# A change to a kernel

A Trainium2 kernel in raw Bass for eight cores. Each change is traced through the code before it is run; then its result is given, and at the end why.

## The inputs

From the reference program:

~~~python
kernel_name = 'mk_seq_postln_d1_jaxref_1024_d004fa'
def setup_inputs(seed: int = 0):
    np.random.seed(seed)
    _w = jnp.asarray
    def _L0_attn_setup():
        import jax, jax.numpy as jnp
        import numpy as np
        B, S, D, H, A = (2, 2048, 1024, 16, 64)
        INIT_STD = 0.02
        key = jax.random.key(seed)
        ks = jax.random.split(key, 5)
        return {'residual': jax.random.normal(ks[0], (B, S, D), dtype=jnp.float32), 'Wq': jax.random.normal(ks[1], (H, D, A), dtype=jnp.float32) * INIT_STD, 'Wk': jax.random.normal(ks[2], (H, D, A), dtype=jnp.float32) * INIT_STD, 'Wv': jax.random.normal(ks[3], (H, D, A), dtype=jnp.float32) * INIT_STD, 'Wo': jax.random.normal(ks[4], (H, A, D), dtype=jnp.float32) * INIT_STD, 'bq': jnp.zeros((H, A), dtype=jnp.float32), 'bk': jnp.zeros((H, A), dtype=jnp.float32), 'bv': jnp.zeros((H, A), dtype=jnp.float32), 'bo': jnp.zeros((D,), dtype=jnp.float32)}
    _L0_attn_in = _L0_attn_setup()
    def _L0_ffn_setup():
        import jax, jax.numpy as jnp
        import numpy as np
        B, S, H, F, E = (2, 2048, 1024, 4096, 8)
        key = jax.random.key(seed)
        ks = jax.random.split(key, 4)
        x = jax.random.normal(ks[0], (B, S, H), dtype=jnp.float32)
        w_router = jax.random.normal(ks[1], (H, E), dtype=jnp.float32) * 0.02
        w1 = jax.random.normal(ks[2], (E, H, F), dtype=jnp.float32) * 0.02
        b1 = jnp.zeros((E, F), dtype=jnp.float32)
        w2 = jax.random.normal(ks[3], (E, F, H), dtype=jnp.float32) * 0.02
        b2 = jnp.zeros((E, H), dtype=jnp.float32)
        return {'x': x, 'w_router': w_router, 'w1': w1, 'b1': b1, 'w2': w2, 'b2': b2}
    _L0_ffn_in = _L0_ffn_setup()
    _d = {
        "L0_attn_residual": _L0_attn_in["residual"],
        "L0_attn_Wq": _L0_attn_in["Wq"],
        "L0_attn_Wk": _L0_attn_in["Wk"],
        "L0_attn_Wv": _L0_attn_in["Wv"],
        "L0_attn_Wo": _L0_attn_in["Wo"],
        "L0_attn_bq": _L0_attn_in["bq"],
        "L0_attn_bk": _L0_attn_in["bk"],
        "L0_attn_bv": _L0_attn_in["bv"],
        "L0_attn_bo": _L0_attn_in["bo"],
        "L0_ffn_w_router": _L0_ffn_in["w_router"],
        "L0_ffn_w1": _L0_ffn_in["w1"],
        "L0_ffn_b1": _L0_ffn_in["b1"],
        "L0_ffn_w2": _L0_ffn_in["w2"],
        "L0_ffn_b2": _L0_ffn_in["b2"],
    }
    _x0 = _d["L0_attn_residual"]
    _d["L0_attn_residual"] = jax.random.normal(jax.random.fold_in(jax.random.key(seed), 1), (8, 2048, 1024), dtype=_x0.dtype)
    del _x0
    return _d
~~~

## The kernel

This version passes the check below. Parts that the changes do not touch are left out, as marked.

~~~python
import numpy as np
import itertools
from contextlib import ExitStack
import concourse.bass as bass
import concourse.mybir as mybir
from concourse.bass_utils import run_bass_kernel_spmd
F32 = mybir.dt.float32
BF16 = mybir.dt.bfloat16
I32 = mybir.dt.int32
U32 = mybir.dt.uint32
AF = mybir.ActivationFunctionType
ALU = mybir.AluOpType
AX = mybir.AxisListType
S, Dm, NH, HA, FF, EX = 2048, 1024, 16, 64, 4096, 8
KB = 1024
BIG = -1.0e9
RING, NB = 5, 16
NPASS = 23
DOWN = list(range(16, 23)) + list(range(16))
LAP = 9
GROUPS = [(g, c) for g in range(4) for c in range(8)]
STEPS = [(gi, d) for gi, (g, c) in enumerate(GROUPS) for d in range(2 * (g + 1))]
NX = len(STEPS)
FIRST = [STEPS.index((gi, 0)) for gi in range(32)]
LAST = [FIRST[gi] + 2 * (GROUPS[gi][0] + 1) - 1 for gi in range(32)]
PIECES = []
M_AT = [0] * 32
for _gi, (_g, _c) in enumerate(GROUPS):
    for _t in range(4):
        for _pc in range(_g + 1):
            PIECES.append(("S", _gi, _t, _pc))
            if _t == 0 and _pc == 0 and _gi > 0:
                M_AT[_gi - 1] = len(PIECES)
                PIECES.append(("M", _gi - 1, 0, 0))
M_AT[31] = len(PIECES)
PIECES.append(("M", 31, 0, 0))
NQ = len(PIECES)
def piece_times():
    due = [0] * NQ
    q = 0
    for gi in range(32):
        while q <= M_AT[gi]:
            due[q] = FIRST[gi] - 2
            q += 1
    at, used, x = [0] * NQ, {}, NX
    for q in range(NQ - 1, -1, -1):
        x = min(x, due[q])
        while x >= -1 and used.get(x, 0) >= (3 if x % 4 == 0 else 2):
            x -= 1
        used[x] = used.get(x, 0) + 1
        at[q] = max(x, -2)
    return at
PIECE_AT = piece_times()
EARLY = [q for q in range(NQ) if PIECE_AT[q] == -2]
BY_STEP = {x: [q for q in range(NQ) if PIECE_AT[q] == x] for x in range(-1, NX)}
EARLY_AFTER = [[q for i, q in enumerate(EARLY) if i * 24 // len(EARLY) == j] for j in range(24)]
NMR = 4
def first_key(x):
    return 2 * x
def build_nc():
    nc = bass.Bass("TRN2", target_bir_lowering=False)
    x_h = nc.dram_tensor("x", [S, Dm], F32, kind="ExternalInput")
    wq_h = nc.dram_tensor("wq", [NH, Dm, HA], F32, kind="ExternalInput")
    wk_h = nc.dram_tensor("wk", [NH, Dm, HA], F32, kind="ExternalInput")
    wv_h = nc.dram_tensor("wv", [NH, Dm, HA], F32, kind="ExternalInput")
    wo_h = nc.dram_tensor("wo", [NH, HA, Dm], F32, kind="ExternalInput")
    bq_h = nc.dram_tensor("bq", [NH, HA], F32, kind="ExternalInput")
    bk_h = nc.dram_tensor("bk", [NH, HA], F32, kind="ExternalInput")
    bv_h = nc.dram_tensor("bv", [NH, HA], F32, kind="ExternalInput")
    bo_h = nc.dram_tensor("bo", [1, Dm], F32, kind="ExternalInput")
    wr_h = nc.dram_tensor("wr", [Dm, EX], F32, kind="ExternalInput")
    w1_h = nc.dram_tensor("w1", [EX, Dm, FF], F32, kind="ExternalInput")
    b1_h = nc.dram_tensor("b1", [EX, FF], F32, kind="ExternalInput")
    w2_h = nc.dram_tensor("w2", [EX, FF, Dm], F32, kind="ExternalInput")
    b2_h = nc.dram_tensor("b2", [EX, Dm], F32, kind="ExternalInput")
    out_h = nc.dram_tensor("out", [S, Dm], F32, kind="ExternalOutput")
    x1_h = nc.dram_tensor("x1d", [S, Dm], F32, kind="Internal")
    x1b_h = nc.dram_tensor("x1bd", [S, Dm], BF16, kind="Internal")
    bhl_h = nc.dram_tensor("bhl", [40, FF + Dm], BF16, kind="Internal")
    ctx = ExitStack()
    AR_BYTES = 212800
    ar = ctx.enter_context(nc.sbuf_tensor("arena", [128, AR_BYTES], mybir.dt.uint8))
    ps = ctx.enter_context(nc.psum_tensor("ps", [128, 8, 512], F32))
    def V(off, dtype, *dims):
        n = int(np.prod(dims)) * mybir.dt.size(dtype)
        assert off % 32 == 0 and off + n <= AR_BYTES, (off, n)
        ap = ar[:, off:off + n].bitcast(dtype)
        if len(dims) > 1:
            names = " ".join(f"d{i}" for i in range(len(dims)))
            kw = {f"d{i}": dims[i] for i in range(len(dims) - 1)}
            ap = ap.rearrange(f"p ({names}) -> p {names}", **kw)
        return ap
    top = [0]
    def take(dtype, *dims):
        off = top[0]
        n = int(np.prod(dims)) * mybir.dt.size(dtype)
        top[0] = off + (n + 31) // 32 * 32
        return V(off, dtype, *dims)
    identb, epsb = take(BF16, 128), take(F32, 1)
    bnst, mv, rstd, nmb, lnv = (take(F32, 2, 12), take(F32, 2, 2), take(F32, 2), take(F32, 2),
                                take(F32, 2))
    idx_i, cnt_i = take(I32, 16), take(I32, 24)
    mA, mB, sel = take(F32, 16), take(F32, 8), take(BF16, 32)
    b1c, b2r = take(BF16, 2, 256), take(BF16, 1024)
    ACC = (top[0] + 63) // 64 * 64
    XTS = ACC + 64 * KB
    G = XTS + 32 * KB
    XBO = G + 80 * KB
    HTO = XBO + 14 * KB
    assert HTO + 13312 <= AR_BYTES, HTO + 13312
    R1, R2, R3, R4, R5, R6 = G + 48 * KB, XTS, ACC, ACC + 32 * KB, G, HTO
    top[0] = XBO
    identf, upper, iota128 = take(F32, 128), take(BF16, 128), take(F32, 128)
# ... lines 114 to 122 left out
    XGO = top[0]
# ... lines 124 to 127 left out
    QT, KT, ZT = V(R1, BF16, 8, 2048), V(R2, BF16, 8, 2048), V(R1, BF16, 8, 2048)
    Vt = V(R3, BF16, 16, 1024)
    XT = V(R4, BF16, 4, 8, 512)
    bst = V(R4 + 24 * KB, F32, 2, 128)
    Wq_in, Wk_in = V(R3, BF16, 16, 8, 64), V(R3 + 16 * KB, BF16, 16, 8, 64)
    Wq, Wk = V(R5, BF16, 8, 16, 64), V(R5 + 16 * KB, BF16, 8, 16, 64)
    Wv = V(R5 + 32 * KB, BF16, 16, 8, 64)
    xst, xb = V(R6, F32, 2, 1024), V(R6 + 8 * KB, BF16, 2, 1024)
    PT = V(R4, BF16, 4, 2, 512)
    lnb, zc = V(R4 + 8 * KB, F32, 2, 512), V(R4 + 12 * KB, F32, 2, 512)
    xr = V(R4 + 16 * KB, F32, 4, 1024)
    b_f, b_hl = V(G, F32, 5120), V(G + 20 * KB, BF16, 5120)
    Wo = V(G + 32 * KB, BF16, 8, 1024)
    x1T, x1b = V(R2, BF16, 2, 8, 128), V(R2 + 4 * KB, BF16, 3, 1024)
    bo_row = b2r
    oh_lo, rv, hi_eq = V(R4, F32, 16, 128), V(R4 + 8 * KB, F32, 16, 3, 16), V(R4 + 11 * KB, F32, 16, 16)
    top[0] = R4 + 12 * KB
    Lg, dl, ex, eqm, rkm, t1 = [take(F32, 16, 8) for _ in range(6)]
    lmax, idx8, ssum, wgt, rank, start, pos, lof, hif = [take(F32, 16) for _ in range(9)]
    Pi, loi, hii = [take(I32, 16) for _ in range(3)]
    assert top[0] <= R4 + 16 * KB
    nE, excl, incl = V(HTO, F32, 8), V(HTO + 32, F32, 8), V(HTO + 64, F32, 8)
    t64 = V(HTO + 128, F32, 8, 8)
    cmpA, cmpB, cmpM = V(HTO + 512, F32, 16, 8), V(HTO + 1024, F32, 8, 16), V(HTO + 1536, F32, 7, 16)
    eid, wg, eqA, wB = [V(HTO + 2048 + 64 * i, F32, 16) for i in range(4)]
    eP, te = V(HTO + 2304, F32, 24), V(HTO + 2400, F32, 8)
    acc = V(ACC, F32, 16, 1024)
    accf = V(ACC, F32, 16 * 1024)
    XTs, XTf, XB = V(XTS, BF16, 16, 8, 128), V(XTS, BF16, 16 * 1024), V(XBO, BF16, 7, 8, 128)
    arb = V(0, BF16, AR_BYTES // 2)
    W1g = [V(G + 16 * KB * i, BF16, 8, 4, 256) for i in range(RING)]
    W2g = [V(G + 16 * KB * i, BF16, 8, 1024) for i in range(RING)]
    HT, hs = V(HTO, BF16, NPASS, 2, 128), V(HTO + 46 * 256, BF16, 3, 256)
    xg = [V(XGO + i * 2 * KB, BF16, 1024) for i in range(4)]
    x_t = x_h.ap().rearrange("(n p) d -> n p d", p=128)
    x1_t = x1_h.ap().rearrange("(n p) d -> n p d", p=128)
    x1b_t = x1b_h.ap().rearrange("(n p) d -> n p d", p=128)
    w_qkv = [h.ap().rearrange("h (p j) a -> p h (j a)", p=128) for h in (wq_h, wk_h, wv_h)]
    wo_p = wo_h.ap().rearrange("h a d -> (h a) d").rearrange("(c p) d -> p c d", p=128)
    wr_p = wr_h.ap().rearrange("(c p) e -> p c e", p=128)
    bq_p = bq_h.ap().rearrange("(g y) a -> g (y a)", g=8)
    bk_p = bk_h.ap().rearrange("(g y) a -> g (y a)", g=8)
    bv_p = bv_h.ap().rearrange("h a -> (h a)").partition_broadcast(128)
    w1_p = w1_h.ap().rearrange("e (dc p) f -> dc p e f", p=128)
    w2_p = w2_h.ap().rearrange("e (fc p) d -> p e fc d", p=128)
    psb = [ps[:, b, :].bitcast(BF16) for b in range(8)]
    def piece(n):
        b, k = divmod(n, 4)
        if k < 2:
            return [(W1g[n % RING][:, :, i, :], w1_p[4 * k + i][:, :, b * 256:(b + 1) * 256])
                    for i in range(4)]
        return [(W2g[n % RING], w2_p[:, :, 2 * b + k - 2, :])]
    def loaded(n):
        return s_w[n % RING], 16 * sum(4 if m % 4 < 2 else 1 for m in range(n % RING, n + 1, RING))
    def sem(name):
        return nc.alloc_semaphore(name=name)
    s_k0, s_idb, s_kset, s_kst = sem("ident_set"), sem("identb"), sem("consts_set"), sem("consts")
    s_xin = [sem("x_in0"), sem("x_in1")]
    s_xcast, s_xtr, s_xev = sem("x_cast"), sem("x_tr"), sem("x_tr_ev")
    s_bin, s_btr, s_bev = sem("bias_in"), sem("bias_tr"), sem("bias_ev")
    s_wqin = [sem(f"wq_in{i}") for i in range(4)]
    s_wkin = [sem(f"wk_in{i}") for i in range(4)]
    s_wvin = sem("wv_in")
# ... lines 191 to 196 left out
    s_rx = [sem(f"rx_in{i}") for i in range(4)]
    s_omm, s_oadd, s_bn, s_agg = sem("o_mm"), sem("o_add"), sem("bn"), sem("bn_agg")
    s_lnv, s_rstd, s_nmb, s_x1, s_x1b = (sem("ln_var"), sem("rstd"), sem("shift"), sem("x1"),
                                         sem("x1_bf"))
    s_x1st = [sem(f"x1_st{i}") for i in range(4)]
    s_x1bst = [sem(f"x1b_st{i}") for i in range(3)]
    s_x1tr, s_x1tev, s_lmm = sem("x1_tr"), sem("x1_tr_ev"), sem("logit_mm")
    s_rt, s_rexp, s_rk, s_pm = sem("route"), sem("route_exp"), sem("rank_mm"), sem("perm_mm")
    s_idx, s_cnt = sem("slot_rows"), sem("pass_counts")
    s_w = [sem(f"w_in{i}") for i in range(RING)]
    s_bl, s_bk, s_bst, s_bdone = sem("b_in"), sem("b_split"), sem("b_st"), sem("b_clear")
    s_b1, s_b2 = [sem("b1_in0"), sem("b1_in1")], sem("b2_in")
    s_xg = [sem(f"xg_in{i}") for i in range(4)]
    s_acc = [sem(f"acc_in{i}") for i in range(4)]
    s_sel, s_rxt, s_rxev, s_xbc = sem("pass_tables"), sem("row_tr"), sem("row_tr_ev"), sem("xb_copy")
    s_u, s_hs, s_t, s_ht = sem("up_mm"), sem("up_ev"), sem("h_tr"), sem("h_tr_ev")
    s_d, s_add = sem("down_mm"), sem("down_add")
    s_ybn, s_yagg, s_ylnv, s_yrstd, s_ynmb, s_ynrm = (sem("y_bn"), sem("y_agg"), sem("y_lnv"),
                                                      sem("y_rstd"), sem("y_shift"), sem("y_norm"))
    s_out = sem("out_st")
    qkv_jobs = 24
    x_before = {0: 0, 6: 1, 12: 2, 18: 3}
    with nc.Block() as blk:
        @blk.gpsimd
        def _(g):
# ... lines 222 to 290 left out
            for p0 in (0, 32):
                g.dma_start(b_f[p0:p0 + 8, 0:FF], b1_h[:, :]).then_inc(s_bl, 16)
                g.dma_start(b_f[p0:p0 + 8, FF:FF + Dm], b2_h[:, :]).then_inc(s_bl, 16)
            g.wait_ge(s_bl, 64)
            g.tensor_copy(b_hl[0:64, :], b_f[0:64, :]).then_inc(s_bk, 1)
            g.wait_ge(s_bk, 1)
            g.tensor_sub(b_hl[32:64, :], b_f[32:64, :], b_hl[32:64, :]).then_inc(s_bk, 1)
            g.wait_ge(s_bk, 2)
            g.dma_start(bhl_h[:, :], b_hl[0:40, :]).then_inc(s_bst, 16)
            g.wait_ge(s_bst, 16)
            def weights(n):
                for dst, src in piece(n):
                    g.dma_start(dst, src).then_inc(s_w[n % RING], 16)
            weights(0)
            weights(1)
            g.wait_ge(s_omm, 16)
            for n in range(2, 5):
                weights(n)
            last_token = g.to_reg(S - 1)
            for i in range(3):
                g.wait_ge(s_x1bst[i], 16 * len(range(i, 16, 3)))
            g.wait_ge(s_idx, 1)
            for t in range(16):
                if t >= 4:
                    g.wait_ge(s_rxt, t - 3)
                g.indirect_dma_start(
                    xg[t % 4], None, x1b_h[:, :],
                    bass.IndirectOffsetOnAxis(ap=idx_i[:, t:t + 1].bitcast(U32), axis=0),
                    bounds_check=last_token, oob_is_err=False).then_inc(s_xg[t % 4], 16)
            for i in range(4):
                g.wait_ge(s_x1st[i], 64)
            g.wait_ge(s_sel, 1)
            for t in range(16):
                g.indirect_dma_start(
                    acc[:, t, :], None, x1_h[:, :],
                    bass.IndirectOffsetOnAxis(ap=idx_i[:, t:t + 1].bitcast(U32), axis=0),
                    bounds_check=last_token, oob_is_err=False).then_inc(s_acc[t // 4], 16)
            for n in range(5, 4 * NB):
                b, k = divmod(n - RING, 4)
                g.wait_ge(s_u if k < 2 else s_d, NPASS * (b + 1))
                weights(n)
            for t in range(16):
                g.wait_ge(s_ynrm, t + 1)
                g.indirect_dma_start(
                    out_h[:, :],
                    bass.IndirectOffsetOnAxis(ap=idx_i[:, t:t + 1].bitcast(U32), axis=0),
                    acc[:, t, :], None,
                    bounds_check=last_token, oob_is_err=False).then_inc(s_out, 16)
            g.wait_ge(s_out, 256)
        @blk.sync
        def _(s):
            s.dma_start(xst[:, 0, :], x_t[0]).then_inc(s_xin[0], 16)
            s.dma_start(xst[:, 1, :], x_t[1]).then_inc(s_xin[1], 16)
            s.dma_start(bst[0:8, 0, :], bq_p).then_inc(s_bin, 16)
            s.dma_start(bst[0:8, 1, :], bk_p).then_inc(s_bin, 16)
            for k in range(2, 16):
                s.wait_ge(s_xcast, k - 1)
                s.dma_start(xst[:, k % 2, :], x_t[k]).then_inc(s_xin[k % 2], 16)
            s.wait_ge(s_qk, 64)
            s.wait_ge(s_v, 32)
            for k in range(4):
                s.dma_start(xr[:, k, :], x_t[k]).then_inc(s_rx[k], 16)
            for k in range(16):
                s.wait_ge(s_x1, k + 1)
                s.dma_start(x1_t[k], xr[:, k % 4, :]).then_inc(s_x1st[k % 4], 16)
                s.wait_ge(s_x1b, k + 1)
                s.dma_start(x1b_t[k], x1b[:, k % 3, :]).then_inc(s_x1bst[k % 3], 16)
                if k >= 2 and k + 2 < 16:
                    s.wait_ge(s_x1st[(k - 2) % 4], 16 * ((k - 2) // 4 + 1))
                    s.dma_start(xr[:, (k + 2) % 4, :], x_t[k + 2]).then_inc(s_rx[(k + 2) % 4], 16)
            s.wait_ge(s_bst, 16)
            s.wait_ge(s_omm, 16)
            s.dma_start(b2r[0:40, :], bhl_h[:, FF:FF + Dm]).then_inc(s_b2, 16)
            for b in range(NB):
                if b >= 2:
                    s.wait_ge(s_u, NPASS * (b - 1))
                s.dma_start(b1c[0:40, b % 2, :], bhl_h[:, b * 256:(b + 1) * 256]
                            ).then_inc(s_b1[b % 2], 16)
        @blk.tensor
        def _(t):
            def x_transposes(k):
                t.wait_ge(s_xcast, k + 1)
                if k >= 2:
                    t.wait_ge(s_xev, k - 1)
                for j in range(8):
                    mm = t.transpose(psb[k % 2][:, j * 128:(j + 1) * 128],
                                     xb[:, k % 2, j * 128:(j + 1) * 128], identb[:, :])
                mm.then_inc(s_xtr, 1)
            def score_piece(q):
                kind, gi, tq, pc = PIECES[q]
                g, c = GROUPS[gi]
                t.wait_ge(s_s1free, q)
                if kind == "M":
                    if gi >= 8:
                        t.wait_ge(s_mfin, 4 * (gi - 8) + 4)
# ... lines 386 to 388 left out
                    mm.then_inc(s_s1, 1)
                    return
                lo = pc * 512
                hi = min(lo + 512, (4 * g + tq + 1) * 128)
# ... lines 393 to 399 left out
                if pc == g:
                    for m in range(2):
                        for hh in range(2):
                            p0 = 64 * hh
                            mm = t.matmul(ps[:, hh, w - 128 + 64 * m:w - 64 + 64 * m],
                                          maskQ[p0:p0 + 64, m, :], eye64[p0:p0 + 64, :],
                                          start=False, stop=(m == 1), tile_position=(p0, 0))
                mm.then_inc(s_s1, 1)
            def scores(x):
# ... lines 409 to 468 left out
            for tg in range(4):
                for j in range(qkv_jobs):
# ... lines 471 to 474 left out
                    if j < 16:
                        n, c = 16 * tg + j, j // 2
                        W = Wk if j % 2 else Wq
                        if tg == 0 and c % 2 == 0:
                            t.wait_ge(s_wkc if j % 2 else s_wqc, c // 2 + 1)
                        if n >= 4:
                            t.wait_ge(s_qkev, n - 3)
# ... lines 482 to 517 left out
            for k in range(19):
# ... lines 519 to 541 left out
                if k >= 3:
                    i = k - 3
                    t.wait_ge(s_x1tev, i + 1)
                    if i == 0:
                        t.wait_ge(s_zcp, 32)
                    for dc in range(8):
                        mm = t.matmul(ps[:, 6, i * 8:(i + 1) * 8], x1T[:, i % 2, dc, :],
                                      wr_bf[:, dc, :], start=(dc == 0), stop=(dc == 7))
                    mm.then_inc(s_lmm, 1)
            t.wait_ge(s_rt, 6)
            t.wait_ge(s_ln, 32)
            t.matmul(ps[:, 7, 0:136], upper[:, :], ohb[:, :, :].rearrange("p t e -> p (t e)"),
                     start=True, stop=False)
            for i in range(16):
                mm = t.matmul(ps[:, 7, (i + 1) * 8:136].rearrange("p (t e) -> p t e", e=8),
                              ones[:, :], ohb[:, i:i + 1, :].to_broadcast([128, 16 - i, 8]),
                              start=False, stop=(i == 15))
            mm.then_inc(s_rk, 1)
            t.wait_ge(s_rt, 27)
            for i in range(16):
                mm = t.matmul(ps[:, 5, 0:48], oh_lo[:, i, :],
                              rv[:, i, :, :].rearrange("p a b -> p (a b)"),
                              start=(i == 0), stop=(i == 15))
            mm.then_inc(s_pm, 1)
            t.wait_ge(s_cnt, 1)
            first = [t.alloc_register(name=f"expert{i}") for i in range(16)]
            for i in range(16):
                t.reg_load(first[i], cnt_i[0:1, i:i + 1])
            uses = itertools.count()
            def by_expert(out, lhsT, tile, offset, n, begin, end):
                with t.register(f"at{next(uses)}") as r:
                    t.reg_add(r, first[tile], G // 2 + offset)
                    v = bass.RuntimeValue.of_register_unchecked(r, min_val=0, max_val=G // 2 + 39 * KB)
                    cols = arb[:, bass.ds(v, n)]
                    twice = t.lower_val(cols.offset * 2)
                    place = bass.RegisterHandle(t.lower_ap(cols).regref, mybir.EngineType.PE)
                    mm = t.matmul(out, lhsT, cols, start=begin, stop=end)
                    t.free_register(twice)
                    t.free_register(place)
                return mm
            def rows_transposed(i):
                t.wait_ge(s_xg[i % 4], 16 * (i // 4 + 1))
                if i >= 2:
                    t.wait_ge(s_rxev, i - 1)
                for j in range(8):
                    mm = t.transpose(psb[6 + i % 2][:, j * 128:(j + 1) * 128],
                                     xg[i % 4][:, j * 128:(j + 1) * 128], identb[:, :])
                mm.then_inc(s_rxt, 1)
            def up(b, k):
                n = NPASS * b + k
                if k == 0:
                    for m in (4 * b, 4 * b + 1):
                        t.wait_ge(*loaded(m))
                    t.wait_ge(s_b1[b % 2], 16 * (b // 2 + 1))
                if n >= 2:
                    t.wait_ge(s_hs, n - 1)
                if b == 0 and k < 16:
                    t.wait_ge(s_rxev, k + 1)
                if b == 0 and k >= 16:
                    t.wait_ge(s_xbc, k - 15)
                for dc in range(8):
                    place = (4 * b + dc // 4) % RING
                    if k < 16:
                        by_expert(ps[:, n % 2, 0:256], XTs[:, k, dc, :], k,
                                  place * 8 * KB + (dc % 4) * 256, 256, dc == 0, False)
                    else:
                        t.matmul(ps[:, n % 2, 0:256], XB[:, k - 16, dc, :],
                                 W1g[place][:, k - 15, dc % 4, :], start=(dc == 0), stop=False)
                t.matmul(ps[:, n % 2, 0:256], sel[0:40, k:k + 1].to_broadcast([40, 128]),
                         b1c[0:40, b % 2, :], start=False, stop=True).then_inc(s_u, 1)
            def hidden_transposed(b, k):
                n = NPASS * b + k
                t.wait_ge(s_hs, n + 1)
                if n >= 2:
                    t.wait_ge(s_ht, n - 1)
                for i in range(2):
                    mm = t.transpose(psb[2 + n % 2][:, i * 128:(i + 1) * 128],
                                     hs[:, n % 3, i * 128:(i + 1) * 128], identb[:, :])
                mm.then_inc(s_t, 1)
            def down(b, j):
                k, m = DOWN[j], NPASS * b + j
                if j == 0:
                    for w in (4 * b + 2, 4 * b + 3):
                        t.wait_ge(*loaded(w))
                    if b == 0:
                        t.wait_ge(s_rxev, 16)
                        t.wait_ge(s_b2, 16)
                t.wait_ge(s_ht, NPASS * b + k + 1)
                if m >= 2:
                    t.wait_ge(s_add, m - 1)
                for i in range(2):
                    place = (4 * b + 2 + i) % RING
                    for half in range(2):
                        out = ps[:, 4 + 2 * (m % 2) + half, :]
                        end = b > 0 and i == 1
                        if k < 16:
                            mm = by_expert(out, HT[:, k, i, :], k, place * 8 * KB + half * 512, 512,
                                           i == 0, end)
                        else:
                            mm = t.matmul(out, HT[:, k, i, :],
                                          W2g[place][:, k - 15, half * 512:(half + 1) * 512],
                                          start=(i == 0), stop=end)
                if b == 0:
                    for half in range(2):
                        mm = t.matmul(ps[:, 4 + 2 * (m % 2) + half, :],
                                      sel[0:40, k:k + 1].to_broadcast([40, 128]),
                                      b2r[0:40, half * 512:(half + 1) * 512],
                                      start=False, stop=True)
                mm.then_inc(s_d, 1)
            t.wait_ge(s_pm, 1)
            t.wait_ge(s_sel, 1)
            rows_transposed(0)
            rows_transposed(1)
            for b in range(NB):
                for k in range(NPASS):
                    up(b, k)
                    if b == 0 and k + 2 < 16:
                        rows_transposed(k + 2)
                    if k > 0:
                        hidden_transposed(b, k - 1)
                    if b > 0 and k < LAP:
                        down(b - 1, NPASS - LAP + k)
                hidden_transposed(b, NPASS - 1)
                for j in range(NPASS - LAP if b < NB - 1 else NPASS):
                    down(b, j)
        @blk.vector
        def _(v):
            def x_cast(k):
                v.wait_ge(s_xin[k % 2], 16 * (k // 2 + 1))
                if k >= 2:
                    v.wait_ge(s_xtr, k - 1)
                v.tensor_copy(xb[:, k % 2, :].rearrange("p (j q) -> p j q", j=8),
                              xst[:, k % 2, :].rearrange("p (q j) -> p j q", j=8)
                              ).then_inc(s_xcast, 1)
            def piece_max(q):
                kind, gi, tq, pc = PIECES[q]
                g, c = GROUPS[gi]
                v.wait_ge(s_s1, q + 1)
                if kind == "M":
                    if gi >= NMR:
                        v.wait_ge(s_s2, 2 * (LAST[gi - NMR] + 1))
# ... lines 683 to 696 left out
            def z_copy(gi):
                v.wait_ge(s_av, 2 * (LAST[gi] + 1))
                if gi >= 2:
                    v.wait_ge(s_zt, gi - 1)
                v.tensor_copy(zc[:, gi % 2, :], ps[:, 6, :]).then_inc(s_zcp, 1)
            def z_out(gi):
                g, c = GROUPS[gi]
                v.wait_ge(s_zcp, gi + 1)
                v.wait_ge(s_rec, gi + 1)
                v.tensor_mul(ZT[:, c, g * 512:(g + 1) * 512], zc[:, gi % 2, :],
                             lnb[:, gi % 2, :]).then_inc(s_zt, 1)
# ... lines 708 to 738 left out
            for k in range(18):
# ... lines 740 to 745 left out
                if 1 <= k < 17:
                    i = k - 1
                    v.wait_ge(s_rstd, i + 1)
                    v.scalar_tensor_tensor(nmb[:, i % 2:i % 2 + 1], mv[:, i % 2, 0:1], -1.0,
                                           rstd[:, i % 2:i % 2 + 1], ALU.mult,
                                           ALU.mult).then_inc(s_nmb, 1)
                if k < 16:
                    v.wait_ge(s_oadd, k + 1)
                    for half in range(2):
                        v.bn_stats(bnst[:, k % 2, 6 * half:6 * half + 6],
                                   xr[:, k % 4, half * 512:(half + 1) * 512]).then_inc(s_bn, 1)
                    v.wait_ge(s_bn, 2 * k + 2)
                    if k >= 2:
# ... lines 759 to 776 left out
            v.wait_ge(s_rt, 3)
            v.scalar_tensor_tensor(eqm, dl, 0.0, e_bc, ALU.is_equal, ALU.mult).then_inc(s_rt, 1)
            v.wait_ge(s_rt, 4)
            v.tensor_reduce(idx8[:, :], eqm, AX.X, ALU.min).then_inc(s_rt, 1)
# ... lines 781 to 808 left out
            v.wait_ge(s_rt, 18)
            v.tensor_scalar(loi[:, :], Pi[:, :], 127, None, ALU.bitwise_and).then_inc(s_rt, 1)
            v.tensor_scalar(hii[:, :], Pi[:, :], 7, None, ALU.arith_shift_right).then_inc(s_rt, 1)
            v.wait_ge(s_rt, 20)
            v.tensor_copy(lof[:, :], loi[:, :]).then_inc(s_rt, 1)
# ... lines 814 to 826 left out
            v.scalar_tensor_tensor(rv[:, :, 2, :],
                                   idx8[:, :].unsqueeze(2).to_broadcast([128, 16, 16]), 8.0, hi_eq,
                                   ALU.add, ALU.mult).then_inc(s_rt, 1)
            v.tensor_tensor(cmpA, incl[:, :].unsqueeze(1).to_broadcast([128, 16, 8]),
                            t128[:, :].unsqueeze(2).to_broadcast([128, 16, 8]),
                            ALU.is_le).then_inc(s_rt, 1)
            v.tensor_tensor(cmpB, excl[:, :].unsqueeze(2).to_broadcast([128, 8, 16]),
                            t128[:, :].unsqueeze(1).to_broadcast([128, 8, 16]),
                            ALU.is_ge).then_inc(s_rt, 1)
            v.tensor_copy(eP[:, 16:23], e0[:, 1:8]).then_inc(s_rt, 1)
            v.wait_ge(s_rt, 29)
            v.reduce_sum(eP[:, 0:16], cmpA, AX.X).then_inc(s_rt, 1)
            v.reduce_sum(te[:, :], cmpB, AX.X).then_inc(s_rt, 1)
            v.wait_ge(s_pm, 1)
            v.tensor_copy(idx_i[:, :], ps[:, 5, 0:16]).then_inc(s_idx, 1)
            v.tensor_copy(wg[:, :], ps[:, 5, 16:32]).then_inc(s_rt, 1)
            v.tensor_copy(eid[:, :], ps[:, 5, 32:48]).then_inc(s_rt, 1)
            v.wait_ge(s_rt, 32)
            v.tensor_scalar(cnt_i[:, 0:16], eP[:, 0:16], 1024.0, None, ALU.mult).then_inc(s_rt, 1)
            v.tensor_scalar(cnt_i[:, 16:24], te[:, :], -1.0, 1024.0, ALU.add, ALU.mult
                            ).then_inc(s_rt, 1)
            v.wait_ge(s_rt, 36)
            v.tensor_scalar(sel[0:40, 0:23], eP[0:40, 0:23], rowid[0:40, 0:1], None,
                            ALU.is_equal).then_inc(s_cnt, 1)
            v.tensor_tensor(eqA[:, :], eid[:, :], eP[:, 0:16], ALU.is_equal).then_inc(s_rt, 1)
            v.tensor_tensor(cmpM, eid[:, :].unsqueeze(1).to_broadcast([128, 7, 16]),
                            e0[:, 1:8].unsqueeze(2).to_broadcast([128, 7, 16]),
                            ALU.is_equal).then_inc(s_rt, 1)
# ... lines 855 to 863 left out
            v.wait_ge(s_cnt, 1)
            begins = [v.alloc_register(name=f"tile{i}") for i in range(7)]
            for i in range(7):
                v.reg_load(begins[i], cnt_i[0:1, 17 + i:18 + i])
            at = [bass.RuntimeValue.of_register_unchecked(r, min_val=0, max_val=15 * KB)
                  for r in begins]
            for i in range(16):
                v.wait_ge(s_rxt, i + 1)
                v.tensor_copy(XTs[:, i, :, :], psb[6 + i % 2].rearrange("p (j q) -> p j q", j=8)
                              ).then_inc(s_rxev, 1)
            v.wait_ge(s_rxev, 16)
            for i in range(7):
                v.tensor_copy(XB[:, i, :, :].rearrange("p j q -> p (j q)"),
                              XTf[:, bass.ds(at[i], KB)]).then_inc(s_xbc, 1)
            def add(b, j):
                k, m = DOWN[j], NPASS * b + j
                v.wait_ge(s_d, m + 1)
                if j <= 7 and m > 0:
                    v.wait_ge(s_add, m)
                rows = acc[:, k, :] if k < 16 else accf[:, bass.ds(at[k - 16], KB)]
                weight = mA[:, k:k + 1] if k < 16 else mB[:, k - 16:k - 15]
                v.scalar_tensor_tensor(
                    rows, ps[:, 4 + 2 * (m % 2):6 + 2 * (m % 2), :].rearrange("p a b -> p (a b)"),
                    weight, rows, ALU.mult, ALU.add).then_inc(s_add, 1)
            def stats(i):
                v.wait_ge(s_add, NPASS * (NB - 1) + 8 + i)
                for half in range(2):
                    v.bn_stats(bnst[:, i % 2, 6 * half:6 * half + 6],
                               acc[:, i, half * 512:(half + 1) * 512]).then_inc(s_ybn, 1)
                v.wait_ge(s_ybn, 2 * i + 2)
                v.bn_aggr(mv[:, i % 2, :], bnst[:, i % 2, :]).then_inc(s_yagg, 1)
            def shift(i):
                v.wait_ge(s_yrstd, i + 1)
                if i >= 2:
                    v.wait_ge(s_ynrm, i - 1)
                v.scalar_tensor_tensor(nmb[:, i % 2:i % 2 + 1], mv[:, i % 2, 0:1], -1.0,
                                       rstd[:, i % 2:i % 2 + 1], ALU.mult,
                                       ALU.mult).then_inc(s_ynmb, 1)
            for i in range(4):
                v.wait_ge(s_acc[i], 64)
# ... lines 904 to 916 left out
        def _(s):
            def x_evac(k):
                s.wait_ge(s_xtr, k + 1)
                s.copy(XT[:, k // 4, :, (k % 4) * 128:(k % 4 + 1) * 128],
                       psb[k % 2].rearrange("p (j q) -> p j q", j=8)).then_inc(s_xev, 1)
            def exponents(x):
                gi, d = STEPS[x]
                g, c = GROUPS[gi]
                for i in range(2):
                    n = first_key(x) + i
                    q0 = max(2 * d + i - 4 * g, 0) * 128
                    s.wait_ge(s_s2, n + 1)
                    if n >= 4:
                        s.wait_ge(s_av, n - 3)
                    s.activation(PT[:, n % 4, :, q0:512], ps[:, 2 + 2 * i:4 + 2 * i, q0:512],
                                 AF.Exp).then_inc(s_exp, 1)
            def reciprocals(gi):
                s.wait_ge(s_av, 2 * (LAST[gi] + 1))
                if gi >= 2:
                    s.wait_ge(s_zt, gi - 1)
                s.activation(lnb[:, gi % 2, :], ps[:, 7, :], AF.Ln).then_inc(s_ln, 1)
                s.wait_ge(s_ln, gi + 1)
                s.activation(lnb[:, gi % 2, :], lnb[:, gi % 2, :], AF.Exp,
                             scale=-1.0).then_inc(s_rec, 1)
# ... lines 941 to 994 left out
            def hidden(b, k):
                n = NPASS * b + k
                s.wait_ge(s_u, n + 1)
                if n >= 3:
                    s.wait_ge(s_t, n - 2)
                s.activation(hs[:, n % 3, :], ps[:, n % 2, 0:256], AF.Relu).then_inc(s_hs, 1)
            def hidden_by_column(b, k):
                n = NPASS * b + k
                s.wait_ge(s_t, n + 1)
                s.copy(HT[:, k, :, :].rearrange("p i q -> p (i q)"), psb[2 + n % 2][:, 0:256]
                       ).then_inc(s_ht, 1)
# ... lines 1006 to 1011 left out
            def norm(i):
                s.wait_ge(s_ynmb, i + 1)
                s.activation(acc[:, i, :], acc[:, i, :], AF.Identity, bias=nmb[:, i % 2:i % 2 + 1],
                             scale=rstd[:, i % 2:i % 2 + 1]).then_inc(s_ynrm, 1)
# ... lines 1016 to 1029 left out
_NC_CACHE = None
def kernel(**inputs):
# ... lines 1032 to 1038 left out
    if _NC_CACHE is None:
        _NC_CACHE = build_nc()
# ... lines 1041 to 1056 left out
~~~

## The check

Each version is built for the chip and then run in the instruction-level simulator with its race detector on. The run must end, and the outputs must be finite and agree with the reference within bounds. A version can fail by a data race, a semaphore race, a deadlock, NaN or inf, wrong values, a read of memory that it has not written, or a refusal by the build. The simulator fills memory that was never written with NaN and refuses most reads of bytes that still belong to an earlier tile.

## Change 1, to the kernel above

~~~diff
--- before.py
+++ after.py
@@ -1,5 +1,4 @@
 import numpy as np
-import itertools
 from contextlib import ExitStack
 import concourse.bass as bass
 import concourse.mybir as mybir
@@ -77,6 +76,7 @@
     x1_h = nc.dram_tensor("x1d", [S, Dm], F32, kind="Internal")
     x1b_h = nc.dram_tensor("x1bd", [S, Dm], BF16, kind="Internal")
     bhl_h = nc.dram_tensor("bhl", [40, FF + Dm], BF16, kind="Internal")
+    w1b_h = nc.dram_tensor("w1b", [EX, Dm, FF], BF16, kind="Internal")
     ctx = ExitStack()
     AR_BYTES = 212800
     ar = ctx.enter_context(nc.sbuf_tensor("arena", [128, AR_BYTES], mybir.dt.uint8))
@@ -154,7 +154,6 @@
     acc = V(ACC, F32, 16, 1024)
     accf = V(ACC, F32, 16 * 1024)
     XTs, XTf, XB = V(XTS, BF16, 16, 8, 128), V(XTS, BF16, 16 * 1024), V(XBO, BF16, 7, 8, 128)
-    arb = V(0, BF16, AR_BYTES // 2)
     W1g = [V(G + 16 * KB * i, BF16, 8, 4, 256) for i in range(RING)]
     W2g = [V(G + 16 * KB * i, BF16, 8, 1024) for i in range(RING)]
     HT, hs = V(HTO, BF16, NPASS, 2, 128), V(HTO + 46 * 256, BF16, 3, 256)
@@ -168,7 +167,7 @@
     bq_p = bq_h.ap().rearrange("(g y) a -> g (y a)", g=8)
     bk_p = bk_h.ap().rearrange("(g y) a -> g (y a)", g=8)
     bv_p = bv_h.ap().rearrange("h a -> (h a)").partition_broadcast(128)
-    w1_p = w1_h.ap().rearrange("e (dc p) f -> dc p e f", p=128)
+    w1_p = w1b_h.ap().rearrange("e (dc p) f -> dc p e f", p=128)
     w2_p = w2_h.ap().rearrange("e (fc p) d -> p e fc d", p=128)
     psb = [ps[:, b, :].bitcast(BF16) for b in range(8)]
     def piece(n):
@@ -204,6 +203,7 @@
     s_rt, s_rexp, s_rk, s_pm = sem("route"), sem("route_exp"), sem("rank_mm"), sem("perm_mm")
     s_idx, s_cnt = sem("slot_rows"), sem("pass_counts")
     s_w = [sem(f"w_in{i}") for i in range(RING)]
+    s_wc = [sem(f"w1_cast{q}") for q in range(4)]
     s_bl, s_bk, s_bst, s_bdone = sem("b_in"), sem("b_split"), sem("b_st"), sem("b_clear")
     s_b1, s_b2 = [sem("b1_in0"), sem("b1_in1")], sem("b2_in")
     s_xg = [sem(f"xg_in{i}") for i in range(4)]
@@ -298,14 +298,18 @@
             g.wait_ge(s_bk, 2)
             g.dma_start(bhl_h[:, :], b_hl[0:40, :]).then_inc(s_bst, 16)
             g.wait_ge(s_bst, 16)
+            for n in range(32):
+                q, e = divmod(n, 8)
+                if n >= 3:
+                    g.wait_ge(s_wc[(n - 3) // 8], 16 * ((n - 3) % 8 + 1))
+                g.dma_start(w1b_h[e, :, q * 1024:(q + 1) * 1024],
+                            w1_h[e, :, q * 1024:(q + 1) * 1024]).then_inc(s_wc[q], 16)
             def weights(n):
                 for dst, src in piece(n):
                     g.dma_start(dst, src).then_inc(s_w[n % RING], 16)
-            weights(0)
-            weights(1)
             g.wait_ge(s_omm, 16)
-            for n in range(2, 5):
-                weights(n)
+            weights(2)
+            weights(3)
             last_token = g.to_reg(S - 1)
             for i in range(3):
                 g.wait_ge(s_x1bst[i], 16 * len(range(i, 16, 3)))
@@ -325,10 +329,11 @@
                     acc[:, t, :], None, x1_h[:, :],
                     bass.IndirectOffsetOnAxis(ap=idx_i[:, t:t + 1].bitcast(U32), axis=0),
                     bounds_check=last_token, oob_is_err=False).then_inc(s_acc[t // 4], 16)
-            for n in range(5, 4 * NB):
-                b, k = divmod(n - RING, 4)
-                g.wait_ge(s_u if k < 2 else s_d, NPASS * (b + 1))
-                weights(n)
+            for b in range(1, NB):
+                g.wait_ge(s_u, NPASS * b)
+                weights(4 * b + 2)
+                g.wait_ge(s_d, NPASS * b)
+                weights(4 * b + 3)
             for t in range(16):
                 g.wait_ge(s_ynrm, t + 1)
                 g.indirect_dma_start(
@@ -350,6 +355,12 @@
             s.wait_ge(s_v, 32)
             for k in range(4):
                 s.dma_start(xr[:, k, :], x_t[k]).then_inc(s_rx[k], 16)
+            s.wait_ge(s_bst, 16)
+            s.dma_start(b1c[0:40, 0, :], bhl_h[:, 0:256]).then_inc(s_b1[0], 16)
+            s.wait_ge(s_wc[0], 128)
+            for n in range(2):
+                for dst, src in piece(n):
+                    s.dma_start(dst, src).then_inc(s_w[n], 16)
             for k in range(16):
                 s.wait_ge(s_x1, k + 1)
                 s.dma_start(x1_t[k], xr[:, k % 4, :]).then_inc(s_x1st[k % 4], 16)
@@ -358,14 +369,23 @@
                 if k >= 2 and k + 2 < 16:
                     s.wait_ge(s_x1st[(k - 2) % 4], 16 * ((k - 2) // 4 + 1))
                     s.dma_start(xr[:, (k + 2) % 4, :], x_t[k + 2]).then_inc(s_rx[(k + 2) % 4], 16)
-            s.wait_ge(s_bst, 16)
+            def weights(n):
+                for dst, src in piece(n):
+                    s.dma_start(dst, src).then_inc(s_w[n % RING], 16)
             s.wait_ge(s_omm, 16)
             s.dma_start(b2r[0:40, :], bhl_h[:, FF:FF + Dm]).then_inc(s_b2, 16)
-            for b in range(NB):
+            for b in range(1, NB):
+                if b % 4 == 0:
+                    s.wait_ge(s_wc[b // 4], 128)
+                if b >= 2:
+                    s.wait_ge(s_d, NPASS * (b - 1))
+                weights(4 * b)
                 if b >= 2:
                     s.wait_ge(s_u, NPASS * (b - 1))
                 s.dma_start(b1c[0:40, b % 2, :], bhl_h[:, b * 256:(b + 1) * 256]
                             ).then_inc(s_b1[b % 2], 16)
+                s.wait_ge(s_u, NPASS * b)
+                weights(4 * b + 1)
         @blk.tensor
         def _(t):
             def x_transposes(k):
@@ -567,18 +587,16 @@
             first = [t.alloc_register(name=f"expert{i}") for i in range(16)]
             for i in range(16):
                 t.reg_load(first[i], cnt_i[0:1, i:i + 1])
-            uses = itertools.count()
-            def by_expert(out, lhsT, tile, offset, n, begin, end):
-                with t.register(f"at{next(uses)}") as r:
-                    t.reg_add(r, first[tile], G // 2 + offset)
-                    v = bass.RuntimeValue.of_register_unchecked(r, min_val=0, max_val=G // 2 + 39 * KB)
-                    cols = arb[:, bass.ds(v, n)]
-                    twice = t.lower_val(cols.offset * 2)
-                    place = bass.RegisterHandle(t.lower_ap(cols).regref, mybir.EngineType.PE)
-                    mm = t.matmul(out, lhsT, cols, start=begin, stop=end)
-                    t.free_register(twice)
-                    t.free_register(place)
+            def by_expert(out, lhsT, at, place, n, begin, end):
+                cols = ar[:, place:place + 14 * KB + 2 * n][:, bass.ds(at, 2 * n)].bitcast(BF16)
+                where = bass.RegisterHandle(t.lower_ap(cols).regref, mybir.EngineType.PE)
+                mm = t.matmul(out, lhsT, cols, start=begin, stop=end)
+                t.free_register(where)
                 return mm
+            def offset(r, k):
+                t.reg_mov(r, first[k])
+                return bass.RuntimeValue.of_register_unchecked(r, min_val=0, max_val=14 * KB,
+                                                               out_of_modulus=2 * KB)
             def rows_transposed(i):
                 t.wait_ge(s_xg[i % 4], 16 * (i // 4 + 1))
                 if i >= 2:
@@ -599,14 +617,16 @@
                     t.wait_ge(s_rxev, k + 1)
                 if b == 0 and k >= 16:
                     t.wait_ge(s_xbc, k - 15)
-                for dc in range(8):
-                    place = (4 * b + dc // 4) % RING
-                    if k < 16:
-                        by_expert(ps[:, n % 2, 0:256], XTs[:, k, dc, :], k,
-                                  place * 8 * KB + (dc % 4) * 256, 256, dc == 0, False)
-                    else:
-                        t.matmul(ps[:, n % 2, 0:256], XB[:, k - 16, dc, :],
-                                 W1g[place][:, k - 15, dc % 4, :], start=(dc == 0), stop=False)
+                with t.register(f"up{n}") as r:
+                    at = offset(r, k) if k < 16 else None
+                    for dc in range(8):
+                        place = (4 * b + dc // 4) % RING
+                        if k < 16:
+                            by_expert(ps[:, n % 2, 0:256], XTs[:, k, dc, :], at,
+                                      G + place * 16 * KB + (dc % 4) * 512, 256, dc == 0, False)
+                        else:
+                            t.matmul(ps[:, n % 2, 0:256], XB[:, k - 16, dc, :],
+                                     W1g[place][:, k - 15, dc % 4, :], start=(dc == 0), stop=False)
                 t.matmul(ps[:, n % 2, 0:256], sel[0:40, k:k + 1].to_broadcast([40, 128]),
                          b1c[0:40, b % 2, :], start=False, stop=True).then_inc(s_u, 1)
             def hidden_transposed(b, k):
@@ -629,18 +649,20 @@
                 t.wait_ge(s_ht, NPASS * b + k + 1)
                 if m >= 2:
                     t.wait_ge(s_add, m - 1)
-                for i in range(2):
-                    place = (4 * b + 2 + i) % RING
-                    for half in range(2):
-                        out = ps[:, 4 + 2 * (m % 2) + half, :]
-                        end = b > 0 and i == 1
-                        if k < 16:
-                            mm = by_expert(out, HT[:, k, i, :], k, place * 8 * KB + half * 512, 512,
-                                           i == 0, end)
-                        else:
-                            mm = t.matmul(out, HT[:, k, i, :],
-                                          W2g[place][:, k - 15, half * 512:(half + 1) * 512],
-                                          start=(i == 0), stop=end)
+                with t.register(f"down{m}") as r:
+                    at = offset(r, k) if k < 16 else None
+                    for i in range(2):
+                        place = (4 * b + 2 + i) % RING
+                        for half in range(2):
+                            out = ps[:, 4 + 2 * (m % 2) + half, :]
+                            end = b > 0 and i == 1
+                            if k < 16:
+                                mm = by_expert(out, HT[:, k, i, :], at,
+                                               G + place * 16 * KB + half * KB, 512, i == 0, end)
+                            else:
+                                mm = t.matmul(out, HT[:, k, i, :],
+                                              W2g[place][:, k - 15, half * 512:(half + 1) * 512],
+                                              start=(i == 0), stop=end)
                 if b == 0:
                     for half in range(2):
                         mm = t.matmul(ps[:, 4 + 2 * (m % 2) + half, :],
@@ -842,7 +864,7 @@
             v.tensor_copy(wg[:, :], ps[:, 5, 16:32]).then_inc(s_rt, 1)
             v.tensor_copy(eid[:, :], ps[:, 5, 32:48]).then_inc(s_rt, 1)
             v.wait_ge(s_rt, 32)
-            v.tensor_scalar(cnt_i[:, 0:16], eP[:, 0:16], 1024.0, None, ALU.mult).then_inc(s_rt, 1)
+            v.tensor_scalar(cnt_i[:, 0:16], eP[:, 0:16], 2048.0, None, ALU.mult).then_inc(s_rt, 1)
             v.tensor_scalar(cnt_i[:, 16:24], te[:, :], -1.0, 1024.0, ALU.add, ALU.mult
                             ).then_inc(s_rt, 1)
             v.wait_ge(s_rt, 36)
~~~

### Trace

1. The hunks, in order.
 - `itertools` and `arb` go.
 - DRAM `w1b_h`, BF16 [8, 1024, 4096], is added, and `w1_p` now views it.
 - `s_wc`, four semaphores, is added.
 - gpsimd: 32 casting DMAs `w1_h` → `w1b_h`, each raising `s_wc[q]`. It now loads only pieces 4b+2 and 4b+3.
 - sync: loads pieces 4b and 4b+1, and `b1c[0:40, 0, :]` earlier.
 - tensor: `by_expert` takes a byte offset in `ar`, with one register per pass.
 - vector: `cnt_i[:, 0:16]` is scaled by 2048 instead of 1024.

2. Bytes named by the new `by_expert`. A `W1g` slot holds 8 experts of 4·256·2 = 2048 B, and a `W2g` slot 8 experts of 1024·2 = 2048 B. Expert 0 gives offset 0 and expert 7 gives 14336 = 14 KB. For `up` at dc=3 the start is 3·512 = 1536, so expert 7 ends at 1536 + 14336 + 512 = 16384, the slot's end. For `down` at half=1: 1024 + 14336 + 1024 = 16384. The 2048 factor fits the byte unit. `cnt_i[:, 16:24]` keeps 1024 and still feeds vector's element offsets into `XTf` and `accf`; `sel` compares `eP`, not `cnt_i`. The addressing is right.

3. Register order. `reg_mov(r, first[k])` runs after the `reg_load` calls, which follow `s_cnt >= 1`. `r` stays constant through one `up` or `down`. `k >= 16` takes no `at` and uses static views. How the builder lowers the bitcast dynamic slice is not printed, so no verdict rests on it.

4. Cast legality. F32 → BF16 is issued from gpsimd, and the Trainium skill's DMA page ties casts to SWDGE. Sync then moves BF16 to BF16, so HWDGE does not cast. W2 pieces still cast F32 → BF16 on gpsimd. Legal queues.

5. Does every W1 load see finished bytes? Block b reads columns b·256 to (b+1)·256. Quarter q holds columns q·1024 onward, so blocks 4q to 4q+3. Sync waits `s_wc[0] >= 128` before pieces 0 and 1, then `s_wc[b // 4] >= 128` at b=4, 8, 12. Each semaphore gets exactly 8·16 = 128, so 128 means all eight experts of the quarter. Blocks 5 to 7 follow b=4 on sync. These readers are covered.

6. Ring reuse. Piece n overwrites piece n−5.
 - 4b replaces 4(b−2)+3; it waits `s_d >= 23(b−1)`.
 - 4b+1 replaces 4(b−1); it waits `s_u >= 23b`.
 - 4b+2 replaces 4(b−1)+1; it waits `s_u >= 23b`.
 - 4b+3 replaces 4(b−1)+2; it waits `s_d >= 23b`.
 At b=1, piece 4 goes to slot 4, first use, after `s_omm >= 16`, which covers ZT there. At b=2: piece 8 waits `s_d` 23, piece 9 `s_u` 46. At b=15: piece 60 waits `s_d` 322, piece 63 `s_d` 345. All match the last reader of each slot.

7. Do two issuing engines on one `s_w` let increments mix? Slot 0 takes 0 and 5 (sync), 10 and 15 (gpsimd), 20 (sync). Piece 10 is issued after `s_u >= 46`, so after `up(1, 0)` waited for `loaded(5)` = 128. Piece 15 follows downs of block 2, which waited for `loaded(10)` = 144. No slot has two pieces in flight, and the four DMAs of a W1 piece are awaited as a full total. Closed.

8. Early loads. Pieces 0 and 1 fill G to G+32 KB, over `b_f` and `b_hl`. Sync has `s_bst >= 16`, which follows both `b_f` reads by way of `s_bk >= 2` and the `b_hl` store. It also waited `s_qk` 64 and `s_v` 32 for the projection weights there. `b1c[0:40, 0, :]` has its own space, its source `bhl_h` is complete at `s_bst`, and `s_b1[0]` gets 16 before block 0 and 32 only after `s_u >= 23` at b=2. Closed on the printed lines.

9. Deadlock? Gpsimd's casts wait only on `s_wc`, raised by its own DMAs. Sync's `s_wc[0]` wait needs only gpsimd. Gpsimd's `s_omm` wait comes after the casts and sync's x1 loop runs meanwhile. Pieces 4b and 4b+1 wait on downs of block b−2 and ups of block b−1, both ahead of `up(b, 0)`. At b=1, 4b+3 waits for `s_d` 23, reached by `down(0, 22)` alongside `up(1, 8)`, before `down(1, 0)`. No cycle is printed.

10. The throttle inside the cast loop: `g.wait_ge(s_wc[(n - 3) // 8], 16 * ((n - 3) % 8 + 1))`, then a DMA with `.then_inc(s_wc[q], 16)`. Which increments can satisfy it?
 - n = 0, 1, 2: three DMAs are issued with no wait, all on `s_wc[0]`.
 - n = 3: wait `s_wc[0] >= 16`. DMAs 0, 1 and 2 are all in flight on that semaphore, up to 48 in total. DMA 1 alone, DMA 2 alone, or parts of the three can make 16.
 - n = 4: wait 32, with 0 to 3 issued, up to 64 possible.
 - n = 10: wait `s_wc[0] >= 128`, a full total; this one is exact.
 - n = 11: wait `s_wc[1] >= 16` with 8, 9, 10 issued there; ambiguous again.
 - n = 31: wait `s_wc[3] >= 80`, while 24 to 30 allow 112.

11. Does one queue's order rescue it? The Trainium skill's DMA page says that a DMA's sixteen engines finish independently, that two DMAs in flight sharing one semaphore can let a later DMA's early completions fill the count for an earlier one, and advises one semaphore per in-flight slot. Issue order on gpsimd therefore does not identify whose increments make 16. The passing code keeps to that elsewhere: `s_xin[k % 2]`, `s_xg[t % 4]`, `s_x1st[k % 4]` hold one DMA each at a wait, while `s_bl >= 64` and `s_acc[i] >= 64` await the total.

12. Does it matter that the wait guards no bytes? The 32 destinations are disjoint and the final 128 is exact, so data stays right. The wait itself is still one that different increments can meet, which the check counts as a semaphore race regardless of the values.

13. Weighing. Addressing, ring reuse and cast-before-read close. The ambiguous wait is met first at n=3, in every run, before any FFN matmul. The remaining doubts are the detector treating SWDGE DMAs of one queue as ordered, or the builder objecting to the dynamic slice. The forecast is a semaphore race on `s_wc[0]` at the fourth cast.

Verdict before the run: it fails with a semaphore race (chance of passing: 16 in 100).

### Result

The version failed with a semaphore race.

~~~text
SemaphoreRace: Pool (I-151) waits for semaphore $175 w1_cast0 >= 16, which can be met by Pool (I-148) (incremented it to 16) and also by Pool (I-150) (incremented it to 48): on hardware the wait may pass after either.
~~~

## Trying a fix

Step 10 found this. Pool's wait for `w1_cast0` >= 16 is the one at n = 3: casts 0, 1 and 2 are in flight on `s_wc[0]`, so I-148 can meet it and so can I-150, whose increment reaches 48. A repair can give each of the three in-flight slots its own semaphore.

~~~diff
--- before.py
+++ after.py
@@ -204,5 +204,5 @@
     s_idx, s_cnt = sem("slot_rows"), sem("pass_counts")
     s_w = [sem(f"w_in{i}") for i in range(RING)]
-    s_wc = [sem(f"w1_cast{q}") for q in range(4)]
+    s_wc = [sem(f"w1_cast{i}") for i in range(3)]
     s_bl, s_bk, s_bst, s_bdone = sem("b_in"), sem("b_split"), sem("b_st"), sem("b_clear")
     s_b1, s_b2 = [sem("b1_in0"), sem("b1_in1")], sem("b2_in")
@@ -302,7 +302,7 @@
                 q, e = divmod(n, 8)
                 if n >= 3:
-                    g.wait_ge(s_wc[(n - 3) // 8], 16 * ((n - 3) % 8 + 1))
+                    g.wait_ge(s_wc[n % 3], 16 * (n // 3))
                 g.dma_start(w1b_h[e, :, q * 1024:(q + 1) * 1024],
-                            w1_h[e, :, q * 1024:(q + 1) * 1024]).then_inc(s_wc[q], 16)
+                            w1_h[e, :, q * 1024:(q + 1) * 1024]).then_inc(s_wc[n % 3], 16)
             def weights(n):
                 for dst, src in piece(n):
@@ -358,5 +358,6 @@
             s.wait_ge(s_bst, 16)
             s.dma_start(b1c[0:40, 0, :], bhl_h[:, 0:256]).then_inc(s_b1[0], 16)
-            s.wait_ge(s_wc[0], 128)
+            for i in range(3):
+                s.wait_ge(s_wc[i], 16 * len(range(i, 8, 3)))
             for n in range(2):
                 for dst, src in piece(n):
@@ -377,5 +378,6 @@
             for b in range(1, NB):
                 if b % 4 == 0:
-                    s.wait_ge(s_wc[b // 4], 128)
+                    for i in range(3):
+                        s.wait_ge(s_wc[i], 16 * len(range(i, 2 * b + 8, 3)))
                 if b >= 2:
                     s.wait_ge(s_d, NPASS * (b - 1))
~~~

Cast n now starts only after cast n − 3, the previous one on its semaphore, has landed, so every count names one set of casts. Sync waits for 48, 48 and 32 before quarter 0 is read, and for 176, 176 and 160 at b = 12. Later increments on a slot are ordered after the counted ones, so sync's waits are unambiguous. The remaining risk is a second fault behind the first, in the left-out lines or the dynamic slices; the ring and early loads recount cleanly. Chance of passing: 85 in 100.

The patched version stopped with an error in the simulator.

~~~text
RuntimeError: Attempt to update semaphore #171 w_in1 in software dma but it must start at 0 and instead its value is 64
~~~

### A second try, on top of the first

The first fault is gone; another that it hid now shows. The message says that `w_in1`, updated by a software DMA, must start at 0 but holds 64. Change 1 lets sync load piece 1, whose four DMAs raise `s_w[1]` to 64. Pool's first use of `s_w[1]` is piece 6, since 6 % 5 = 1 and 6 % 4 = 2, so `weights(4 * b + 2)` at b = 1 meets that 64. Before the change Pool loaded every piece. Slots 0 and 4 have the same slip at pieces 10 and 14, and slots 2 and 3 are shared the other way round. A repair can give each issuing engine its own semaphore per slot, and `loaded` must then count only that engine's pieces. One semaphore per k would not serve: pieces 0 and 4 can be in flight together.

~~~diff
--- before.py
+++ after.py
@@ -178,5 +178,7 @@
         return [(W2g[n % RING], w2_p[:, :, 2 * b + k - 2, :])]
     def loaded(n):
-        return s_w[n % RING], 16 * sum(4 if m % 4 < 2 else 1 for m in range(n % RING, n + 1, RING))
+        side = n % 4 // 2
+        return s_w[RING * side + n % RING], 16 * sum(
+            1 if side else 4 for m in range(n % RING, n + 1, RING) if m % 4 // 2 == side)
     def sem(name):
         return nc.alloc_semaphore(name=name)
@@ -203,5 +205,5 @@
     s_rt, s_rexp, s_rk, s_pm = sem("route"), sem("route_exp"), sem("rank_mm"), sem("perm_mm")
     s_idx, s_cnt = sem("slot_rows"), sem("pass_counts")
-    s_w = [sem(f"w_in{i}") for i in range(RING)]
+    s_w = [sem(f"w_in{i}") for i in range(2 * RING)]
     s_wc = [sem(f"w1_cast{i}") for i in range(3)]
     s_bl, s_bk, s_bst, s_bdone = sem("b_in"), sem("b_split"), sem("b_st"), sem("b_clear")
@@ -307,5 +309,5 @@
             def weights(n):
                 for dst, src in piece(n):
-                    g.dma_start(dst, src).then_inc(s_w[n % RING], 16)
+                    g.dma_start(dst, src).then_inc(s_w[RING + n % RING], 16)
             g.wait_ge(s_omm, 16)
             weights(2)
~~~

Sync's pieces keep indices 0 to 4 and Pool's take 5 to 9, so each semaphore is raised by one kind of DMA and Pool's start at 0. `loaded(5)` is 128 on index 0, `loaded(6)` 16 on index 6 and `loaded(10)` 16 on index 5. The waits that reuse a slot are unchanged and still order each later piece after the earlier one's reads. Five more semaphores are needed, a small risk against the 256 on the core, of which some are reserved. A later fault in the FFN blocks could still show. Chance of passing: 84 in 100.

The patched version passed the check.

The pass confirms that both messages are gone and that the recounted waits and the split `s_w` hold together; the patched version was not run on a chip. The patch cures both faults. It keeps three casts in flight, the BF16 copy of W1 and the loads from two engines, gives up no overlap, and needs ten `s_w` semaphores instead of five. The printed code shows no other place to mend.

## Why change 1 failed

The first rule is the message's: a wait must not be one that different increments in flight can meet. Before the change there was no cast loop, and the printed waits on shared DMA semaphores asked for full totals. By the printed lines no data was at risk: the cast destinations are disjoint, and sync still awaited the full 128 per quarter before reading. What the shared count lost was the throttle's own meaning: parts of several casts could meet a wait while cast n − 3 was still unfinished.

The second rule was hidden by the first stop: a semaphore that a software DMA raises must be at 0 when software DMA first uses it. The second message gives it, and the Trainium skill's DMA page likewise asks for a dedicated semaphore that is 0 at its first DMA use. Before the change one engine issued every piece through the software path, so each `s_w` was at 0 at its first use and belonged to that path alone. What a chip would do with a shared one is not shown: the simulator refused it. The message shows the refusal only for a count already present at Pool's first use; whether slots 2 and 3, where Pool came first, would also have been refused is not shown.

The trace in hindsight. Steps 10 and 11 decided the first failure, and step 12 kept the data out of that fault.

Step 7 put the right question, two issuing engines on one `s_w`, but asked only whether increments mix. Its count of pieces in flight holds. Its "Closed" does not, because it left out the value at which Pool first meets the semaphore. Step 4 checked the queues for casting and not the semaphores that the two paths share.

Step 13's doubt about one queue being taken as ordered is settled by the first message. Its doubt about the dynamic slice is settled by the patched version, which passed with `by_expert` as the change wrote it. Step 8 rested partly on left-out lines, and that pass bears it out.

To carry over. When a change throttles DMAs with several in flight, check the increments that each wait does not count: each must be ordered after the wait, or after the increments that the wait counts. Waiting for the full total issued so far, or giving each in-flight slot its own semaphore, brings that about. When it moves some DMAs to another engine, check also that each semaphore which a software DMA raises is still at 0 at the first software DMA on it; separate semaphores for the software and the hardware DMAs make sure of that.
